# A change to a kernel

A Trainium2 kernel in raw Bass. Each change is traced through the code before it is run; then its result is given, and at the end why.

## The inputs

The reference program's inputs, by name, type and shape:

~~~text
x: float32 [32, 64, 512]
ctx_4096: float32 [32, 64, 512]
L0_xattn_Wq: float32 [512, 4096]
L0_xattn_bq: float32 [4096]
L0_xattn_Wkv: float32 [512, 2048]
L0_xattn_bkv: float32 [2048]
L0_xattn_Wo: float32 [4096, 512]
L0_xattn_bo: float32 [512]
L0_ffn_W: float32 [512, 512]
L0_ffn_mask: bool [512, 512]
~~~

## The kernel

This version passes the check below. Parts that the changes do not touch are left out, as marked.

~~~python
from contextlib import ExitStack
import concourse.bass as bass
from concourse import mybir
F32 = mybir.dt.float32
F32R = mybir.dt.float32r
U8 = mybir.dt.uint8
ALU = mybir.AluOpType
ACT = mybir.ActivationFunctionType
AX_X = mybir.AxisListType.X
P = 128
EPS = 1e-5
def xattn_ffn(nc, x, ctxT, wq, bqkv, wkv, wo, bo, ffn_wT, ffn_maskT, out):
    TOKENS, D = x.shape
    NKV, HD, NB = bqkv.shape
    GQ = NB - 2
    L = 64
    KT = D // P
    HALVES = 2
    HT = TOKENS // HALVES
    GT = 512
    NG = HT // GT
    NT = GT // P
    HN = HT // P
    STEPS = NKV * NG
    KVW = NKV * HD
    SCALE = float(HD) ** -0.5
    FFN_ORDER = [0, 2, 3, 1]
    assert HD == P and HALVES == 2 and NG == 2 and NT == 4 and KT == 4 and GQ == 4 and D == GQ * HD
    with ExitStack() as ctx:
        def sb(name, shape, dt=F32):
            return ctx.enter_context(nc.sbuf_tensor(name, shape, dt))
        def sem(name):
            return ctx.enter_context(nc.semaphore(name))
        xT_hi = sb("xT_hi", [P, KT, HT], F32R)
        xT_lo = sb("xT_lo", [P, KT, HT], F32R)
# ... lines 36 to 38 left out
        wq_hi = sb("wq_hi", [P, KT, GQ * HD], F32R)
        wq_lo = sb("wq_lo", [P, KT, GQ * HD], F32R)
        wkv_hi = sb("wkv_hi", [P, 2, KT, HD], F32R)
        wkv_lo = sb("wkv_lo", [P, 2, KT, HD], F32R)
        wo_hi = sb("wo_hi", [P, GQ, D], F32R)
        wo_lo = sb("wo_lo", [P, GQ, D], F32R)
# ... lines 45 to 55 left out
        q_hi = sb("q_hi", [P, GT // L, GQ, L], F32R)
        q_lo = sb("q_lo", [P, GT // L, GQ, L], F32R)
        k_parts = sb("k_parts", [P, GT // L, 2, L], F32R)
        v_hi = sb("v_hi", [P, NT, HD], F32R)
        v_lo = sb("v_lo", [P, NT, HD], F32R)
        probs = sb("probs", [P, 2, 8, L])
        vT = probs[:, 0, :, :].rearrange("p x m -> p (x m)")
        pT_hi = sb("pT_hi", [P, NT, 2 * P], F32R)
        pT_lo = sb("pT_lo", [P, NT, 2 * P], F32R)
        o_hi = sb("o_hi", [P, NT, GQ, 2, L], F32R)
        o_lo = sb("o_lo", [P, NT, GQ, 2, L], F32R)
        row_max = sb("row_max", [P, 16])
        row_sum = sb("row_sum", [P, 16])
        row_inv = sb("row_inv", [P, 16])
        stats = sb("stats", [P, NT, 6])
        mean, gap, var, root, guess, square, rstd = [
            sb(n, [P, NT]) for n in ("mean", "gap", "var", "root", "guess", "square", "rstd")]
        ps01 = ctx.enter_context(nc.psum_tensor("ps01", [P, 2, 512], F32))
        ps = [ctx.enter_context(nc.psum_tensor(f"ps{b}", [P, 512], F32)) for b in range(2, 6)]
        ps67 = ctx.enter_context(nc.psum_tensor("ps67", [P, 2, 512], F32))
        def bank(b):
            return ps01[:, b, :] if b < 2 else ps67[:, b - 6, :] if b >= 6 else ps[b - 2][:, :]
        B_K, B_Q, B_O, B_VT, B_V = 2, [3, 4, 2, 3], [6, 7, 0, 1], 5, 4
        S_BANKS, B_Y, B_X = [ps01, ps67], [5, 2, 3, 4], [6, 7, 5, 4]
        B_F = [2, 3, 0, 1]
        qkv_loaded, qkv_hi_done, qkv_ready = sem("qkv_loaded"), sem("qkv_hi_done"), sem("qkv_ready")
        wo_loaded, wo_hi_done, wo_ready = sem("wo_loaded"), sem("wo_hi_done"), sem("wo_ready")
        kv_loaded, bias_set = sem("kv_loaded"), sem("bias_set")
        kv_ready = sem("kv_ready")
        ffn_loaded, ffn_masked = sem("ffn_loaded"), sem("ffn_masked")
        ffn_hi_done, ffn_ready = sem("ffn_hi_done"), sem("ffn_ready")
# ... lines 87 to 93 left out
        xn_done, xT_mm, xT_hi_done, xT_ready = sem("xn_done"), sem("xT_mm"), sem("xT_hi_done"), sem("xT_ready")
        k_mm, k_hi_done, k_ready = sem("k_mm"), sem("k_hi_done"), sem("k_ready")
        q_mm, q_hi_done, q_ready = sem("q_mm"), sem("q_hi_done"), sem("q_ready")
        vT_mm, vT_done = sem("vT_mm"), sem("vT_done")
        v_mm, v_hi_done, v_ready = sem("v_mm"), sem("v_hi_done"), sem("v_ready")
        s_mm, term_out, summed = sem("s_mm"), sem("term_out"), sem("summed")
        max_done, shifted = sem("max_done"), sem("shifted")
        exp_done, sum_done, inv_done = sem("exp_done"), sem("sum_done"), sem("inv_done")
        probs_ready = sem("probs_ready")
        pT_mm, pT_hi_done, pT_ready = sem("pT_mm"), sem("pT_hi_done"), sem("pT_ready")
        o_mm, o_hi_done, o_ready = sem("o_mm"), sem("o_hi_done"), sem("o_ready")
        y_mm, y_left = sem("y_mm"), sem("y_left")
# ... lines 106 to 113 left out
        def f32(ap):
            return ap.bitcast(F32)
        def score_term(i, term):
            return S_BANKS[i][:, :, :].rearrange("p i (x two m) -> p (i x) two m", two=2, m=L)[:, :, term, :]
        def acc_group(n):
            return acc[:, n * NT:(n + 1) * NT, :]
        def rest(r):
            u = FFN_ORDER[r - 4]
            return wo_stage[:, :, :] if u < NG else acc_group(u - NG)
        def place(r):
            return r % 2
# ... lines 125 to 127 left out
            def load_qkv(g, half):
                if not (isinstance(g, int) and half * NKV + g == 0):
                    sp.wait_ge(qkv_ready, half * NKV + g)
                sp.dma_start(wkv_stage[:, 0, :, :], wk_heads[g]).then_inc(kv_loaded, 16)
                sp.dma_start(wkv_stage[:, 1, :, :], wv_heads[g]).then_inc(kv_loaded, 16)
                sp.dma_start(bias_stage[:, :], bqkv[g]).then_inc(kv_loaded, 16)
                sp.dma_start(wq_stage[:, :, :], wq_heads[g]).then_inc(qkv_loaded, 16)
            def load_wo(g, half):
                if not (isinstance(g, int) and half * NKV + g == 0):
                    sp.wait_ge(wo_ready, half * NKV + g)
                sp.dma_start(wo_stage[:, :, :], wo_heads[g]).then_inc(wo_loaded, 16)
            def load_x(r):
                if r:
                    sp.wait_ge(xT_mm, r * NT)
                sp.dma_start(x_stage[:, :, :], x_groups[r]).then_inc(x_loaded, 16)
            def load_ctx(r):
                for k in range(KT):
                    c = r * KT + k
                    if c >= 2:
                        sp.wait_ge(ctx_ready, c - 1)
                    sp.dma_start(ctx_stage[:, c % 2, :], ctx_tiles[k, r]).then_inc(ctx_loaded[c % 2], 16)
            def load_acc(r):
                if r >= NG:
                    sp.wait_ge(y_left, NT + (STEPS - NG + (r - NG) + 1) * NT)
                    sp.dma_start(out_groups[r - NG], acc_group(r - NG)).then_inc(spilled, 16)
                    sp.wait_ge(spilled, 16 * (r - NG + 1))
                sp.dma_start(acc_group(r % NG), x_groups[r]).then_inc(acc_loaded, 16)
# ... lines 155 to 190 left out
        def _(pool):
            pool.dma_start(bo_all[:, :], bo.broadcast_to([P, D])).then_inc(bo_loaded, 16)
            nc.gpsimd.memset(ident[:, :], 0.0).then_inc(ident_zero, 1)
            pool.wait_ge(ident_zero, 1)
            nc.gpsimd.affine_select(out=ident[:, :], in_=ident[:, :], compare_op=ALU.not_equal, fill=1.0,
                                    base=0, pattern=[[-1, P]], channel_multiplier=1).then_inc(ident_ready, 1)
            def kv_parts(G):
                pool.wait_ge(qkv_hi_done, G * 2 + 1)
                nc.gpsimd.tensor_tensor(wkv_lo[:, :, :, :], wkv_stage[:, :, :, :], f32(wkv_hi[:, :, :, :]),
                                        ALU.subtract).then_inc(kv_ready, 1)
            def q_parts(G):
                pool.wait_ge(qkv_hi_done, G * 2 + 2)
                nc.gpsimd.tensor_tensor(wq_lo[:, :, :], wq_stage[:, :, :], f32(wq_hi[:, :, :]),
                                        ALU.subtract).then_inc(qkv_ready, 1)
            def wo_parts(G):
                pool.wait_ge(wo_hi_done, G + 1)
                nc.gpsimd.tensor_tensor(wo_lo[:, :, :], wo_stage[:, :, :], f32(wo_hi[:, :, :]),
                                        ALU.subtract).then_inc(wo_ready, 1)
            def ctx_parts(r, tiles=range(KT)):
                for k in tiles:
                    c = r * KT + k
                    t = slice(place(r) * GT, (place(r) + 1) * GT)
                    pool.wait_ge(ctx_hi_done, c + 1)
                    nc.gpsimd.tensor_tensor(cT_lo[:, k, t], ctx_stage[:, c % 2, :], f32(cT_hi[:, k, t]),
                                            ALU.subtract).then_inc(ctx_ready, 1)
            def acc_parts(r):
                pool.wait_ge(acc_loaded, 16 * (r + 1))
                for t in range((r % NG) * NT, (r % NG) * NT + NT):
                    last = nc.gpsimd.tensor_tensor(acc[:, t, :], acc[:, t, :], bo_all[:, :], ALU.add)
                last.then_inc(acc_ready, 1)
            kv_parts(0)
            ctx_parts(0)
            q_parts(0)
            pool.wait_ge(bo_loaded, 16)
            acc_parts(0)
            ctx_parts(1)
            for half in range(HALVES):
                if half:
                    ctx_parts(2, (0, 1))
                    kv_parts(half * NKV)
                    ctx_parts(2, (2, 3))
                    q_parts(half * NKV)
                    acc_parts(2)
                    ctx_parts(3)
                wo_parts(half * NKV)
                acc_parts(2 * half + 1)
                with pool.Fori(1, NKV) as g:
                    kv_parts(half * NKV + g)
                    q_parts(half * NKV + g)
                    wo_parts(half * NKV + g)
            pool.wait_ge(ffn_hi_done, 1)
            nc.gpsimd.tensor_tensor(wq_lo[:, :, :], wq_stage[:, :, :], f32(wq_hi[:, :, :]),
                                    ALU.subtract).then_inc(ffn_ready, 1)
        @block.scalar
        def _(act):
            def copy(o, i, bias=0.0):
                return nc.scalar.activation(o, i, ACT.Identity, bias=bias)
            def kv_hi_parts(G):
                act.wait_ge(kv_loaded, G * 48 + 48)
                copy(bias_now[:, :], bias_stage[:, :]).then_inc(bias_set, 1)
                copy(wkv_hi[:, :, :, :], wkv_stage[:, :, :, :]).then_inc(qkv_hi_done, 1)
            def wq_hi_part(G):
                act.wait_ge(qkv_loaded, G * 16 + 16)
                copy(wq_hi[:, :, :], wq_stage[:, :, :]).then_inc(qkv_hi_done, 1)
            def wo_hi_part(G):
                act.wait_ge(wo_loaded, G * 16 + 16)
                copy(wo_hi[:, :, :], wo_stage[:, :, :]).then_inc(wo_hi_done, 1)
            def ctx_hi_parts(r, tiles=range(KT)):
                for k in tiles:
                    c = r * KT + k
                    act.wait_ge(ctx_loaded[c % 2], 16 * (c // 2 + 1))
                    copy(cT_hi[:, k, place(r) * GT:(place(r) + 1) * GT], ctx_stage[:, c % 2, :]).then_inc(ctx_hi_done, 1)
            def roots(r):
                act.wait_ge(var_done, r + 1)
                nc.scalar.activation(root[:, :], var[:, :], ACT.Sqrt).then_inc(root_done, 1)
            def xT_hi_parts(r):
                for j in range(NT):
                    act.wait_ge(xT_mm, r * NT + (j + 1))
                    t = place(r) * NT + j
                    copy(xT_hi[:, :, t * P:(t + 1) * P],
                         bank(B_X[j]).rearrange("p (k t) -> p k t", k=KT)).then_inc(xT_hi_done, 1)
            def k_hi_part(S, G, n):
                act.wait_ge(k_mm, S + 1)
                if n == 0:
                    act.wait_ge(bias_set, G + 1)
                copy(k_parts[:, :, 0, :], bank(B_K).rearrange("p (b l) -> p b l", l=L),
                     bias_now[:, GQ:GQ + 1]).then_inc(k_hi_done, 1)
            def q_hi_part(S, h):
                act.wait_ge(q_mm, S * GQ + (h + 1))
                copy(q_hi[:, :, h, :], bank(B_Q[h]).rearrange("p (b l) -> p b l", l=L),
                     bias_now[:, h:h + 1]).then_inc(q_hi_done, 1)
            def vT_part(S):
                act.wait_ge(vT_mm, S + 1)
                copy(vT, bank(B_VT), bias_now[:, GQ + 1:GQ + 2]).then_inc(vT_done, 1)
            def v_hi_part(S):
                act.wait_ge(v_mm, S + 1)
                copy(v_hi[:, :, :], bank(B_V).rearrange("p (t d) -> p t d", d=HD)).then_inc(v_hi_done, 1)
            def score_terms(S):
                for i in range(2):
                    act.wait_ge(s_mm, S * 2 + (i + 1))
                    copy(probs[:, i, :, :], score_term(i, 1)).then_inc(term_out, 1)
            def exps(S):
                for i in range(2):
                    act.wait_ge(shifted, S * 2 + (i + 1))
                    nc.scalar.activation(probs[:, i, :, :], probs[:, i, :, :], ACT.Exp, scale=SCALE).then_inc(exp_done, 1)
            def pT_hi_parts(S):
                for i in range(2):
                    act.wait_ge(pT_mm, S * 2 + (i + 1))
                    copy(pT_hi[:, 2 * i:2 * i + 2, :], ps01[:, i, :].rearrange("p (t q) -> p t q", t=2)).then_inc(pT_hi_done, 1)
            def step(S, G, n, more=True, refill=None):
                if more:
                    k_hi_part(S + 1, G + 1, 1 - n)
                    q_hi_part(S + 1, 0)
                    q_hi_part(S + 1, 1)
                if n == 0:
                    wo_hi_part(G)
                for i in range(4):
                    r, b = i // 2, i % 2
                    act.wait_ge(o_mm, S * 4 + (i + 1))
                    copy(o_hi[:, 2 * r:2 * r + 2, :, b, :].rearrange("p t h l -> p (t h) l"),
                         bank(B_O[i]).rearrange("p (x l) -> p x l", l=L)).then_inc(o_hi_done, 1)
                if refill is not None:
                    if refill < 4:
                        ctx_hi_parts(refill, (0, 1))
                    roots(refill)
                if more:
                    vT_part(S + 1)
                    q_hi_part(S + 1, 2)
                    q_hi_part(S + 1, 3)
                    v_hi_part(S + 1)
                    score_terms(S + 1)
                    exps(S + 1)
                    if n == 0 and (refill is None or refill < 4):
                        kv_hi_parts(G + 1)
                    if refill is not None and refill < 4:
                        ctx_hi_parts(refill, (2, 3))
                    if n == 0 and (refill is None or refill < 4):
                        wq_hi_part(G + 1)
                    pT_hi_parts(S + 1)
                if refill is not None:
                    xT_hi_parts(refill)
            kv_hi_parts(0)
            ctx_hi_parts(0)
            wq_hi_part(0)
            roots(0)
            k_hi_part(0, 0, 0)
            vT_part(0)
            v_hi_part(0)
            xT_hi_parts(0)
            for h in range(GQ):
                q_hi_part(0, h)
            roots(1)
            score_terms(0)
            exps(0)
            ctx_hi_parts(1)
            pT_hi_parts(0)
            xT_hi_parts(1)
            for half in range(HALVES):
                S0, G0 = half * STEPS, half * NKV
                with act.Fori(0, NKV - 1) as g:
# ... lines 351 to 353 left out
                if half:
                    act.wait_ge(ffn_masked, 1)
                    copy(wq_hi[:, :, :], wq_stage[:, :, :]).then_inc(ffn_hi_done, 1)
                step(S0 + (STEPS - 1), G0 + (NKV - 1), 1, more=(half == 0), refill=2 * half + 3)
            for r in (6, 7):
# ... lines 359 to 361 left out
        def _(dve):
            def low(o, psum, hi, bias=None):
                if bias is None:
                    return nc.vector.tensor_tensor(o, psum, f32(hi), ALU.subtract)
                return nc.vector.scalar_tensor_tensor(out=o, in0=psum, scalar=bias, in1=f32(hi),
                                                      op0=ALU.add, op1=ALU.subtract)
            def norm_input(r):
                return x_stage[:, :, :] if r < 4 else rest(r)
            def norm_stats(r):
                if r < 4:
                    dve.wait_ge(x_loaded, 16 * (r + 1))
                elif FFN_ORDER[r - 4] < NG:
                    dve.wait_ge(rest_loaded, 16 if r == 4 else 32)
                else:
                    dve.wait_ge(y_left, NT + (2 * STEPS - 2 + FFN_ORDER[r - 4] - NG + 1) * NT)
                for j in range(NT):
                    last = nc.vector.bn_stats(stats[:, j, :], norm_input(r)[:, j, :])
                last.then_inc(stats_done, 1)
                dve.wait_ge(stats_done, r + 1)
                nc.vector.tensor_tensor(mean[:, :], stats[:, :, 1], stats[:, :, 4], ALU.add)
                nc.vector.tensor_tensor(gap[:, :], stats[:, :, 1], stats[:, :, 4], ALU.subtract)
                nc.vector.tensor_tensor(var[:, :], stats[:, :, 2], stats[:, :, 5], ALU.add).then_inc(aggr_done, 1)
                dve.wait_ge(aggr_done, r * 2 + 1)
                nc.vector.tensor_scalar(mean[:, :], mean[:, :], 0.5, None, ALU.mult)
                nc.vector.tensor_tensor(gap[:, :], gap[:, :], gap[:, :], ALU.mult)
                nc.vector.tensor_scalar(var[:, :], var[:, :], 1.0 / D, EPS, ALU.mult, ALU.add).then_inc(aggr_done, 1)
                dve.wait_ge(aggr_done, r * 2 + 2)
                nc.vector.scalar_tensor_tensor(out=var[:, :], in0=gap[:, :], scalar=0.25, in1=var[:, :],
                                               op0=ALU.mult, op1=ALU.add).then_inc(var_done, 1)
            def normed(r):
                dve.wait_ge(root_done, r + 1)
                nc.vector.reciprocal(guess[:, :], root[:, :]).then_inc(newton, 1)
                dve.wait_ge(newton, r * 4 + 1)
                nc.vector.tensor_tensor(square[:, :], guess[:, :], guess[:, :], ALU.mult).then_inc(newton, 1)
                dve.wait_ge(newton, r * 4 + 2)
                nc.vector.tensor_tensor(square[:, :], square[:, :], var[:, :], ALU.mult).then_inc(newton, 1)
                dve.wait_ge(newton, r * 4 + 3)
                nc.vector.tensor_scalar(square[:, :], square[:, :], -0.5, 1.5, ALU.mult, ALU.add).then_inc(newton, 1)
                dve.wait_ge(newton, r * 4 + 4)
                nc.vector.tensor_tensor(rstd[:, :], guess[:, :], square[:, :], ALU.mult).then_inc(rstd_done, 1)
                dve.wait_ge(rstd_done, r + 1)
                for j in range(NT):
                    nc.vector.tensor_scalar(x_stage[:, j, :], norm_input(r)[:, j, :], mean[:, j:j + 1],
                                            rstd[:, j:j + 1], ALU.subtract, ALU.mult).then_inc(xn_done, 1)
            def xT_lo_parts(r):
                for j in range(NT):
                    dve.wait_ge(xT_hi_done, r * NT + (j + 1))
                    t = place(r) * NT + j
                    low(xT_lo[:, :, t * P:(t + 1) * P], bank(B_X[j]).rearrange("p (k t) -> p k t", k=KT),
                        xT_hi[:, :, t * P:(t + 1) * P]).then_inc(xT_ready, 1)
            def k_lo_part(S):
                dve.wait_ge(k_hi_done, S + 1)
                low(k_parts[:, :, 1, :], bank(B_K).rearrange("p (b l) -> p b l", l=L), k_parts[:, :, 0, :],
                    bias_now[:, GQ:GQ + 1]).then_inc(k_ready, 1)
            def q_lo_part(S, h):
                dve.wait_ge(q_hi_done, S * GQ + (h + 1))
                low(q_lo[:, :, h, :], bank(B_Q[h]).rearrange("p (b l) -> p b l", l=L),
                    q_hi[:, :, h, :], bias_now[:, h:h + 1]).then_inc(q_ready, 1)
            def v_lo_part(S):
                dve.wait_ge(v_hi_done, S + 1)
                low(v_lo[:, :, :], bank(B_V).rearrange("p (t d) -> p t d", d=HD), v_hi[:, :, :]).then_inc(v_ready, 1)
            def softmax(S):
                for i in range(2):
                    dve.wait_ge(term_out, S * 2 + (i + 1))
                    nc.vector.tensor_tensor(probs[:, i, :, :], score_term(i, 0), probs[:, i, :, :],
                                            ALU.add).then_inc(summed, 1)
                    dve.wait_ge(summed, S * 2 + (i + 1))
                    nc.vector.tensor_reduce(row_max[:, 8 * i:8 * i + 8], probs[:, i, :, :], AX_X,
                                            ALU.max).then_inc(max_done, 1)
                for i in range(2):
                    dve.wait_ge(max_done, S * 2 + (i + 1))
                    nc.vector.tensor_tensor(probs[:, i, :, :], probs[:, i, :, :],
                                            row_max[:, 8 * i:8 * i + 8].unsqueeze(2).broadcast_to([P, 8, L]),
                                            ALU.subtract).then_inc(shifted, 1)
                for i in range(2):
                    dve.wait_ge(exp_done, S * 2 + (i + 1))
                    last = nc.vector.tensor_reduce(row_sum[:, 8 * i:8 * i + 8], probs[:, i, :, :], AX_X, ALU.add)
                last.then_inc(sum_done, 1)
                dve.wait_ge(sum_done, S + 1)
                nc.vector.reciprocal(row_inv[:, :], row_sum[:, :]).then_inc(inv_done, 1)
                dve.wait_ge(inv_done, S + 1)
                for i in range(2):
                    nc.vector.tensor_tensor(probs[:, i, :, :], probs[:, i, :, :],
                                            row_inv[:, 8 * i:8 * i + 8].unsqueeze(2).broadcast_to([P, 8, L]),
                                            ALU.mult).then_inc(probs_ready, 1)
            def pT_lo_parts(S):
                for i in range(2):
                    dve.wait_ge(pT_hi_done, S * 2 + (i + 1))
                    low(pT_lo[:, 2 * i:2 * i + 2, :], ps01[:, i, :].rearrange("p (t q) -> p t q", t=2),
                        pT_hi[:, 2 * i:2 * i + 2, :]).then_inc(pT_ready, 1)
            def step(S, half, n, more=True, refill=None):
                if more:
                    k_lo_part(S + 1)
                    q_lo_part(S + 1, 0)
                    q_lo_part(S + 1, 1)
                for i in range(4):
                    r, b = i // 2, i % 2
                    dve.wait_ge(o_hi_done, S * 4 + (i + 1))
                    low(o_lo[:, 2 * r:2 * r + 2, :, b, :].rearrange("p t h l -> p (t h) l"),
                        bank(B_O[i]).rearrange("p (x l) -> p x l", l=L),
                        o_hi[:, 2 * r:2 * r + 2, :, b, :].rearrange("p t h l -> p (t h) l")).then_inc(o_ready, 1)
                if refill is not None:
                    norm_stats(refill)
                if more:
                    q_lo_part(S + 1, 2)
                    q_lo_part(S + 1, 3)
                    v_lo_part(S + 1)
                    softmax(S + 1)
                if refill is not None:
                    normed(refill)
                dve.wait_ge(acc_ready, half * NG + n + 1)
                for j in range(NT):
                    t = n * NT + j
                    dve.wait_ge(y_mm, S * NT + (j + 1))
                    nc.vector.tensor_tensor(acc[:, t, :], bank(B_Y[j]), acc[:, t, :], ALU.add).then_inc(y_left, 1)
                if more:
                    pT_lo_parts(S + 1)
                if refill is not None:
                    xT_lo_parts(refill)
            def ffn_sums(r):
                for j in range(NT):
                    dve.wait_ge(f_mm, (r - 4) * NT + (j + 1))
                    nc.vector.tensor_tensor(rest(r)[:, j, :], bank(B_F[j]), rest(r)[:, j, :], ALU.add).then_inc(f_added, 1)
            nc.vector.memset(gap[:, :], 0.0).then_inc(y_left, NT)
            norm_stats(0)
            normed(0)
            k_lo_part(0)
            v_lo_part(0)
            xT_lo_parts(0)
            q_lo_part(0, 0)
            q_lo_part(0, 1)
            q_lo_part(0, 2)
            norm_stats(1)
            q_lo_part(0, 3)
            softmax(0)
            normed(1)
            pT_lo_parts(0)
            xT_lo_parts(1)
            for half in range(HALVES):
                S0 = half * STEPS
                with dve.Fori(0, NKV - 1) as g:
# ... lines 503 to 505 left out
                if half:
                    dve.wait_ge(ffn_loaded, 32)
                    nc.vector.tensor_tensor(wq_stage[:, :, :], wq_stage[:, :, :], mask_stage, ALU.mult).then_inc(ffn_masked, 1)
                step(S0 + (STEPS - 1), half, 1, more=(half == 0), refill=2 * half + 3)
            norm_stats(6)
# ... lines 511 to 515 left out
            normed(7)
            ffn_sums(6)
            xT_lo_parts(7)
            ffn_sums(7)
        @block.tensor
        def _(pe):
            def product(o, pairs):
                for n, ((a_hi, a_lo), (b_hi, b_lo)) in enumerate(pairs):
                    nc.tensor.matmul(o, a_hi, b_hi, start=(n == 0), stop=False)
                    nc.tensor.matmul(o, a_hi, b_lo, start=False, stop=False)
                    mm = nc.tensor.matmul(o, a_lo, b_hi, start=False, stop=(n == len(pairs) - 1))
                return mm
            def turn_x(r):
                for j in range(NT):
                    pe.wait_ge(xn_done, r * NT + (j + 1))
                    for k in range(KT):
                        mm = nc.tensor.transpose(bank(B_X[j])[:, k * P:(k + 1) * P], x_stage[:, j, k * P:(k + 1) * P],
                                                 ident[:, :])
                    mm.then_inc(xT_mm, 1)
            def proj_k(n):
                t = slice(n * GT, (n + 1) * GT)
                product(bank(B_K), [((wkv_hi[:, 0, k, :], wkv_lo[:, 0, k, :]), (cT_hi[:, k, t], cT_lo[:, k, t]))
                                    for k in range(KT)]).then_inc(k_mm, 1)
            def proj_v(n):
                t = slice(n * GT, (n + 1) * GT)
                product(bank(B_VT), [((wkv_hi[:, 1, k, :], wkv_lo[:, 1, k, :]), (cT_hi[:, k, t], cT_lo[:, k, t]))
                                     for k in range(KT)]).then_inc(vT_mm, 1)
            def turn_v(S):
                pe.wait_ge(vT_done, S + 1)
                for j in range(NT):
                    mm = nc.tensor.transpose(bank(B_V)[:, j * P:(j + 1) * P], vT[:, j * P:(j + 1) * P], ident[:, :])
                mm.then_inc(v_mm, 1)
            def proj_q(n, h):
                t = slice(n * GT, (n + 1) * GT)
                product(bank(B_Q[h]), [((wq_hi[:, k, h * HD:(h + 1) * HD], wq_lo[:, k, h * HD:(h + 1) * HD]),
                                        (xT_hi[:, k, t], xT_lo[:, k, t])) for k in range(KT)]).then_inc(q_mm, 1)
            def scores(S):
                for i in range(2):
                    for c in range(8):
                        b, hp = 4 * i + 2 * (c // 4) + c % 2, (c // 2) % 2
                        o = S_BANKS[i][:, c // 4, (c % 4) * 2 * L:(c % 4 + 1) * 2 * L]
                        heads = slice(2 * hp, 2 * hp + 2)
                        nc.tensor.matmul(o, q_hi[:, b, heads, :].rearrange("p h l -> p (h l)"),
                                         k_parts[:, b, :, :].rearrange("p i m -> p (i m)"),
                                         start=True, stop=False, skip_group_check=True)
                        mm = nc.tensor.matmul(o[:, 0:L], q_lo[:, b, heads, :].rearrange("p h l -> p (h l)"),
                                              k_parts[:, b, 0, :], start=False, stop=True, skip_group_check=True)
                    mm.then_inc(s_mm, 1)
            def turn_probs(S):
                for i in range(2):
                    pe.wait_ge(probs_ready, S * 2 + (i + 1))
                    for c in range(4):
                        mm = nc.tensor.transpose(ps01[:, i, c * P:(c + 1) * P],
                                                 probs[:, i, 2 * c:2 * c + 2, :].rearrange("p b m -> p (b m)"),
                                                 ident[:, :])
                    mm.then_inc(pT_mm, 1)
            def attend(r):
                for j in (2 * r, 2 * r + 1):
                    for a, w in ((v_hi, pT_hi), (v_hi, pT_lo), (v_lo, pT_hi)):
                        for b in range(2):
                            o = bank(B_O[2 * r + b])[:, (j % 2) * 256:(j % 2) * 256 + 256]
                            mm = nc.tensor.matmul(o, a[b * L:(b + 1) * L, j, :], w[b * L:(b + 1) * L, j, :],
                                                  start=(a is v_hi and w is pT_hi), stop=(a is v_lo))
                            if j % 2 == 1 and a is v_lo:
                                mm.then_inc(o_mm, 1)
            def project_out():
                for j in range(NT):
                    product(bank(B_Y[j]), [((o_hi[:, j, h, :, :].rearrange("p b l -> p (b l)"),
                                             o_lo[:, j, h, :, :].rearrange("p b l -> p (b l)")),
                                            (wo_hi[:, h, :], wo_lo[:, h, :])) for h in range(GQ)]).then_inc(y_mm, 1)
            def step(S, G, half, n, more=True, refill=None):
                if more:
                    m = 1 - n
                    last = n == 1 and refill is not None
                    filled = 2 * half + 1 if m else 2 * half + 2 if last else 2 * half
                    if m == 0:
                        pe.wait_ge(kv_ready, G + 2)
                    pe.wait_ge(ctx_ready, (filled + 1) * KT)
                    pe.wait_ge(y_left, S * NT + 2)
                    proj_k(m)
                    pe.wait_ge(y_left, S * NT + 4)
                    if m == 0:
                        pe.wait_ge(qkv_ready, G + 2)
                    pe.wait_ge(xT_ready, (filled + 1) * NT)
                    proj_q(m, 0)
                    proj_q(m, 1)
                else:
                    pe.wait_ge(xT_ready, refill * NT)
                pe.wait_ge(pT_ready, S * 2 + 2)
                pe.wait_ge(v_ready, S + 1)
                attend(0)
                attend(1)
                if more:
                    proj_v(m)
                    pe.wait_ge(k_ready, S + 2)
                    proj_q(m, 2)
                    pe.wait_ge(q_ready, S * GQ + (GQ + 2))
                    proj_q(m, 3)
                    turn_v(S + 1)
                pe.wait_ge(o_ready, S * 4 + 4)
                if more:
                    pe.wait_ge(q_ready, S * GQ + 2 * GQ)
                    scores(S + 1)
                    pe.wait_ge(v_ready, S + 2)
                if n == 0:
                    pe.wait_ge(wo_ready, G + 1)
                project_out()
                if more:
                    turn_probs(S + 1)
                if refill is not None:
                    pe.wait_ge(y_left, S * NT + 2 * NT)
                    turn_x(refill)
            def ffn(r):
                pe.wait_ge(xT_ready, (r + 1) * NT)
                for j in range(NT):
                    if r > 4:
                        pe.wait_ge(f_added, (r - 5) * NT + j + 1)
                    t = slice((place(r) * NT + j) * P, (place(r) * NT + j + 1) * P)
                    product(bank(B_F[j]), [((xT_hi[:, k, t], xT_lo[:, k, t]), (wq_hi[:, k, :], wq_lo[:, k, :]))
                                           for k in range(KT)]).then_inc(f_mm, 1)
            pe.wait_ge(ident_ready, 1)
            pe.wait_ge(kv_ready, 1)
            pe.wait_ge(ctx_ready, KT)
            proj_k(0)
            proj_v(0)
            turn_v(0)
            pe.wait_ge(v_ready, 1)
            turn_x(0)
            pe.wait_ge(qkv_ready, 1)
            pe.wait_ge(xT_ready, NT)
            proj_q(0, 0)
            proj_q(0, 1)
            pe.wait_ge(k_ready, 1)
            proj_q(0, 2)
            pe.wait_ge(q_ready, 1)
            proj_q(0, 3)
            pe.wait_ge(q_ready, GQ)
            scores(0)
            turn_probs(0)
            turn_x(1)
            for half in range(HALVES):
                S0, G0 = half * STEPS, half * NKV
                with pe.Fori(0, NKV - 1) as g:
                    step(S0 + g * NG, G0 + g, half, 0)
# ... lines 660 to 669 left out
def kernel(x, ctx_4096, L0_xattn_Wq, L0_xattn_bq, L0_xattn_Wkv, L0_xattn_bkv, L0_xattn_Wo, L0_xattn_bo,
# ... lines 671 to 674 left out
    B, S, D = x.shape
    HD = 128
    heads = np.asarray(L0_xattn_bq).reshape(8, 4, HD)
# ... lines 678 to 691 left out
    args = {n: nc.dram_tensor(n, a.shape, mybir.dt.from_np(a.dtype), kind="ExternalInput").ap() for n, a in arrays.items()}
    out = nc.dram_tensor("out", (B * S, D), F32, kind="ExternalOutput").ap()
# ... lines 694 to 697 left out
~~~

## The check

Each version is built for the chip and then run in the instruction-level simulator with its race detector on. The run must end, and the outputs must be finite and agree with the reference within bounds. A version can fail by a data race, a semaphore race, a deadlock, NaN or inf, wrong values, a read of memory that it has not written, or a refusal by the build. The simulator fills memory that was never written with NaN and refuses most reads of bytes that still belong to an earlier tile.

## Change 1, to the kernel above

~~~diff
--- before.py
+++ after.py
@@ -59,7 +59,7 @@
         v_hi = sb("v_hi", [P, NT, HD], F32R)
         v_lo = sb("v_lo", [P, NT, HD], F32R)
         probs = sb("probs", [P, 2, 8, L])
-        vT = probs[:, 0, :, :].rearrange("p x m -> p (x m)")
+        vT = probs[:, 1, :, :].rearrange("p x m -> p (x m)")
         pT_hi = sb("pT_hi", [P, NT, 2 * P], F32R)
         pT_lo = sb("pT_lo", [P, NT, 2 * P], F32R)
         o_hi = sb("o_hi", [P, NT, GQ, 2, L], F32R)
@@ -75,8 +75,8 @@
         ps67 = ctx.enter_context(nc.psum_tensor("ps67", [P, 2, 512], F32))
         def bank(b):
             return ps01[:, b, :] if b < 2 else ps67[:, b - 6, :] if b >= 6 else ps[b - 2][:, :]
-        B_K, B_Q, B_O, B_VT, B_V = 2, [3, 4, 2, 3], [6, 7, 0, 1], 5, 4
-        S_BANKS, B_Y, B_X = [ps01, ps67], [5, 2, 3, 4], [6, 7, 5, 4]
+        B_K, B_Q, B_O, B_VT, B_V = 2, [3, 4, 5, 2], [6, 7, 0, 1], 3, 4
+        S_BANKS, B_Y, B_T, B_X = [ps67, ps01], [5, 2, 3, 4], [6, 0], [7, 1, 5, 4]
         B_F = [2, 3, 0, 1]
         qkv_loaded, qkv_hi_done, qkv_ready = sem("qkv_loaded"), sem("qkv_hi_done"), sem("qkv_ready")
         wo_loaded, wo_hi_done, wo_ready = sem("wo_loaded"), sem("wo_hi_done"), sem("wo_ready")
@@ -285,18 +285,23 @@
             def v_hi_part(S):
                 act.wait_ge(v_mm, S + 1)
                 copy(v_hi[:, :, :], bank(B_V).rearrange("p (t d) -> p t d", d=HD)).then_inc(v_hi_done, 1)
-            def score_terms(S):
-                for i in range(2):
-                    act.wait_ge(s_mm, S * 2 + (i + 1))
-                    copy(probs[:, i, :, :], score_term(i, 1)).then_inc(term_out, 1)
-            def exps(S):
-                for i in range(2):
-                    act.wait_ge(shifted, S * 2 + (i + 1))
-                    nc.scalar.activation(probs[:, i, :, :], probs[:, i, :, :], ACT.Exp, scale=SCALE).then_inc(exp_done, 1)
+            def score_term_out(S, i):
+                act.wait_ge(s_mm, S * 2 + (i + 1))
+                copy(probs[:, i, :, :], score_term(i, 1)).then_inc(term_out, 1)
+            def exps(S, i):
+                act.wait_ge(shifted, S * 2 + (i + 1))
+                nc.scalar.activation(probs[:, i, :, :], probs[:, i, :, :], ACT.Exp, scale=SCALE).then_inc(exp_done, 1)
+            def values_and_exps(S):
+                score_term_out(S, 0)
+                vT_part(S)
+                exps(S, 0)
+                v_hi_part(S)
+                score_term_out(S, 1)
+                exps(S, 1)
             def pT_hi_parts(S):
                 for i in range(2):
                     act.wait_ge(pT_mm, S * 2 + (i + 1))
-                    copy(pT_hi[:, 2 * i:2 * i + 2, :], ps01[:, i, :].rearrange("p (t q) -> p t q", t=2)).then_inc(pT_hi_done, 1)
+                    copy(pT_hi[:, :, i * P:(i + 1) * P], bank(B_T[i]).rearrange("p (t q) -> p t q", q=P)).then_inc(pT_hi_done, 1)
             def step(S, G, n, more=True, refill=None):
                 if more:
                     k_hi_part(S + 1, G + 1, 1 - n)
@@ -314,12 +319,9 @@
                         ctx_hi_parts(refill, (0, 1))
                     roots(refill)
                 if more:
-                    vT_part(S + 1)
                     q_hi_part(S + 1, 2)
                     q_hi_part(S + 1, 3)
-                    v_hi_part(S + 1)
-                    score_terms(S + 1)
-                    exps(S + 1)
+                    values_and_exps(S + 1)
                     if n == 0 and (refill is None or refill < 4):
                         kv_hi_parts(G + 1)
                     if refill is not None and refill < 4:
@@ -334,14 +336,11 @@
             wq_hi_part(0)
             roots(0)
             k_hi_part(0, 0, 0)
-            vT_part(0)
-            v_hi_part(0)
             xT_hi_parts(0)
             for h in range(GQ):
                 q_hi_part(0, h)
+            values_and_exps(0)
             roots(1)
-            score_terms(0)
-            exps(0)
             ctx_hi_parts(1)
             pT_hi_parts(0)
             xT_hi_parts(1)
@@ -420,35 +419,30 @@
             def v_lo_part(S):
                 dve.wait_ge(v_hi_done, S + 1)
                 low(v_lo[:, :, :], bank(B_V).rearrange("p (t d) -> p t d", d=HD), v_hi[:, :, :]).then_inc(v_ready, 1)
-            def softmax(S):
-                for i in range(2):
-                    dve.wait_ge(term_out, S * 2 + (i + 1))
-                    nc.vector.tensor_tensor(probs[:, i, :, :], score_term(i, 0), probs[:, i, :, :],
-                                            ALU.add).then_inc(summed, 1)
-                    dve.wait_ge(summed, S * 2 + (i + 1))
-                    nc.vector.tensor_reduce(row_max[:, 8 * i:8 * i + 8], probs[:, i, :, :], AX_X,
-                                            ALU.max).then_inc(max_done, 1)
-                for i in range(2):
-                    dve.wait_ge(max_done, S * 2 + (i + 1))
-                    nc.vector.tensor_tensor(probs[:, i, :, :], probs[:, i, :, :],
-                                            row_max[:, 8 * i:8 * i + 8].unsqueeze(2).broadcast_to([P, 8, L]),
-                                            ALU.subtract).then_inc(shifted, 1)
-                for i in range(2):
-                    dve.wait_ge(exp_done, S * 2 + (i + 1))
-                    last = nc.vector.tensor_reduce(row_sum[:, 8 * i:8 * i + 8], probs[:, i, :, :], AX_X, ALU.add)
-                last.then_inc(sum_done, 1)
-                dve.wait_ge(sum_done, S + 1)
-                nc.vector.reciprocal(row_inv[:, :], row_sum[:, :]).then_inc(inv_done, 1)
-                dve.wait_ge(inv_done, S + 1)
-                for i in range(2):
-                    nc.vector.tensor_tensor(probs[:, i, :, :], probs[:, i, :, :],
-                                            row_inv[:, 8 * i:8 * i + 8].unsqueeze(2).broadcast_to([P, 8, L]),
-                                            ALU.mult).then_inc(probs_ready, 1)
+            def softmax(S, i):
+                rows = slice(8 * i, 8 * i + 8)
+                n = S * 2 + (i + 1)
+                dve.wait_ge(term_out, n)
+                nc.vector.tensor_tensor(probs[:, i, :, :], score_term(i, 0), probs[:, i, :, :], ALU.add).then_inc(summed, 1)
+                dve.wait_ge(summed, n)
+                nc.vector.tensor_reduce(row_max[:, rows], probs[:, i, :, :], AX_X, ALU.max).then_inc(max_done, 1)
+                dve.wait_ge(max_done, n)
+                nc.vector.tensor_tensor(probs[:, i, :, :], probs[:, i, :, :],
+                                        row_max[:, rows].unsqueeze(2).broadcast_to([P, 8, L]),
+                                        ALU.subtract).then_inc(shifted, 1)
+                dve.wait_ge(exp_done, n)
+                nc.vector.tensor_reduce(row_sum[:, rows], probs[:, i, :, :], AX_X, ALU.add).then_inc(sum_done, 1)
+                dve.wait_ge(sum_done, n)
+                nc.vector.reciprocal(row_inv[:, rows], row_sum[:, rows]).then_inc(inv_done, 1)
+                dve.wait_ge(inv_done, n)
+                nc.vector.tensor_tensor(probs[:, i, :, :], probs[:, i, :, :],
+                                        row_inv[:, rows].unsqueeze(2).broadcast_to([P, 8, L]),
+                                        ALU.mult).then_inc(probs_ready, 1)
             def pT_lo_parts(S):
                 for i in range(2):
                     dve.wait_ge(pT_hi_done, S * 2 + (i + 1))
-                    low(pT_lo[:, 2 * i:2 * i + 2, :], ps01[:, i, :].rearrange("p (t q) -> p t q", t=2),
-                        pT_hi[:, 2 * i:2 * i + 2, :]).then_inc(pT_ready, 1)
+                    low(pT_lo[:, :, i * P:(i + 1) * P], bank(B_T[i]).rearrange("p (t q) -> p t q", q=P),
+                        pT_hi[:, :, i * P:(i + 1) * P]).then_inc(pT_ready, 1)
             def step(S, half, n, more=True, refill=None):
                 if more:
                     k_lo_part(S + 1)
@@ -465,8 +459,9 @@
                 if more:
                     q_lo_part(S + 1, 2)
                     q_lo_part(S + 1, 3)
+                    softmax(S + 1, 0)
                     v_lo_part(S + 1)
-                    softmax(S + 1)
+                    softmax(S + 1, 1)
                 if refill is not None:
                     normed(refill)
                 dve.wait_ge(acc_ready, half * NG + n + 1)
@@ -486,14 +481,13 @@
             norm_stats(0)
             normed(0)
             k_lo_part(0)
+            xT_lo_parts(0)
+            for h in range(GQ):
+                q_lo_part(0, h)
+            softmax(0, 0)
             v_lo_part(0)
-            xT_lo_parts(0)
-            q_lo_part(0, 0)
-            q_lo_part(0, 1)
-            q_lo_part(0, 2)
+            softmax(0, 1)
             norm_stats(1)
-            q_lo_part(0, 3)
-            softmax(0)
             normed(1)
             pT_lo_parts(0)
             xT_lo_parts(1)
@@ -519,11 +513,14 @@
             ffn_sums(7)
         @block.tensor
         def _(pe):
-            def product(o, pairs):
+            def product(o, pairs, between=None):
+                last = 3 * len(pairs) - 1
                 for n, ((a_hi, a_lo), (b_hi, b_lo)) in enumerate(pairs):
-                    nc.tensor.matmul(o, a_hi, b_hi, start=(n == 0), stop=False)
-                    nc.tensor.matmul(o, a_hi, b_lo, start=False, stop=False)
-                    mm = nc.tensor.matmul(o, a_lo, b_hi, start=False, stop=(n == len(pairs) - 1))
+                    for i, (a, b) in enumerate(((a_hi, b_hi), (a_hi, b_lo), (a_lo, b_hi))):
+                        mm = nc.tensor.matmul(o, a, b, start=(3 * n + i == 0), stop=(3 * n + i == last),
+                                              skip_group_check=between is not None)
+                        if between is not None and 3 * n + i < last:
+                            between(3 * n + i)
                 return mm
             def turn_x(r):
                 for j in range(NT):
@@ -536,36 +533,37 @@
                 t = slice(n * GT, (n + 1) * GT)
                 product(bank(B_K), [((wkv_hi[:, 0, k, :], wkv_lo[:, 0, k, :]), (cT_hi[:, k, t], cT_lo[:, k, t]))
                                     for k in range(KT)]).then_inc(k_mm, 1)
-            def proj_v(n):
+            def proj_q(n, h, between=None):
+                t = slice(n * GT, (n + 1) * GT)
+                product(bank(B_Q[h]), [((wq_hi[:, k, h * HD:(h + 1) * HD], wq_lo[:, k, h * HD:(h + 1) * HD]),
+                                        (xT_hi[:, k, t], xT_lo[:, k, t])) for k in range(KT)], between).then_inc(q_mm, 1)
+            def proj_v(n, between):
                 t = slice(n * GT, (n + 1) * GT)
                 product(bank(B_VT), [((wkv_hi[:, 1, k, :], wkv_lo[:, 1, k, :]), (cT_hi[:, k, t], cT_lo[:, k, t]))
-                                     for k in range(KT)]).then_inc(vT_mm, 1)
+                                     for k in range(KT)], between).then_inc(vT_mm, 1)
             def turn_v(S):
                 pe.wait_ge(vT_done, S + 1)
                 for j in range(NT):
                     mm = nc.tensor.transpose(bank(B_V)[:, j * P:(j + 1) * P], vT[:, j * P:(j + 1) * P], ident[:, :])
                 mm.then_inc(v_mm, 1)
-            def proj_q(n, h):
-                t = slice(n * GT, (n + 1) * GT)
-                product(bank(B_Q[h]), [((wq_hi[:, k, h * HD:(h + 1) * HD], wq_lo[:, k, h * HD:(h + 1) * HD]),
-                                        (xT_hi[:, k, t], xT_lo[:, k, t])) for k in range(KT)]).then_inc(q_mm, 1)
-            def scores(S):
-                for i in range(2):
-                    for c in range(8):
-                        b, hp = 4 * i + 2 * (c // 4) + c % 2, (c // 2) % 2
-                        o = S_BANKS[i][:, c // 4, (c % 4) * 2 * L:(c % 4 + 1) * 2 * L]
-                        heads = slice(2 * hp, 2 * hp + 2)
-                        nc.tensor.matmul(o, q_hi[:, b, heads, :].rearrange("p h l -> p (h l)"),
-                                         k_parts[:, b, :, :].rearrange("p i m -> p (i m)"),
-                                         start=True, stop=False, skip_group_check=True)
-                        mm = nc.tensor.matmul(o[:, 0:L], q_lo[:, b, heads, :].rearrange("p h l -> p (h l)"),
-                                              k_parts[:, b, 0, :], start=False, stop=True, skip_group_check=True)
-                    mm.then_inc(s_mm, 1)
+            def score(i, m):
+                b = m // 2
+                o = S_BANKS[i][:, b // 4, (b % 4) * 2 * L:(b % 4 + 1) * 2 * L]
+                heads = slice(2 * i, 2 * i + 2)
+                if m % 2 == 0:
+                    nc.tensor.matmul(o, q_hi[:, b, heads, :].rearrange("p h l -> p (h l)"),
+                                     k_parts[:, b, :, :].rearrange("p i m -> p (i m)"),
+                                     start=True, stop=False, skip_group_check=True)
+                else:
+                    mm = nc.tensor.matmul(o[:, 0:L], q_lo[:, b, heads, :].rearrange("p h l -> p (h l)"),
+                                          k_parts[:, b, 0, :], start=False, stop=True, skip_group_check=True)
+                    if m == 15:
+                        mm.then_inc(s_mm, 1)
             def turn_probs(S):
                 for i in range(2):
                     pe.wait_ge(probs_ready, S * 2 + (i + 1))
-                    for c in range(4):
-                        mm = nc.tensor.transpose(ps01[:, i, c * P:(c + 1) * P],
+                    for c in range(NT):
+                        mm = nc.tensor.transpose(bank(B_T[i])[:, c * P:(c + 1) * P],
                                                  probs[:, i, 2 * c:2 * c + 2, :].rearrange("p b m -> p (b m)"),
                                                  ident[:, :])
                     mm.then_inc(pT_mm, 1)
@@ -578,11 +576,33 @@
                                                   start=(a is v_hi and w is pT_hi), stop=(a is v_lo))
                             if j % 2 == 1 and a is v_lo:
                                 mm.then_inc(o_mm, 1)
-            def project_out():
-                for j in range(NT):
+            def project_out(values, between=None):
+                for j in range(NT):
+                    if j == NT - 1 and between is not None:
+                        pe.wait_ge(v_ready, values)
                     product(bank(B_Y[j]), [((o_hi[:, j, h, :, :].rearrange("p b l -> p (b l)"),
                                              o_lo[:, j, h, :, :].rearrange("p b l -> p (b l)")),
-                                            (wo_hi[:, h, :], wo_lo[:, h, :])) for h in range(GQ)]).then_inc(y_mm, 1)
+                                            (wo_hi[:, h, :], wo_lo[:, h, :])) for h in range(GQ)],
+                            between if j == 0 else None).then_inc(y_mm, 1)
+            def under_q(S):
+                def between(n):
+                    score(0, n)
+                return between
+            def under_v(S):
+                def between(n):
+                    if n < 5:
+                        score(0, 11 + n)
+                    elif n == 5:
+                        pe.wait_ge(q_ready, (S + 1) * GQ)
+                    else:
+                        score(1, n - 6)
+                return between
+            def under_y(S):
+                def between(n):
+                    if n == 2:
+                        turn_v(S)
+                    score(1, 5 + n)
+                return between
             def step(S, G, half, n, more=True, refill=None):
                 if more:
                     m = 1 - n
@@ -606,22 +626,22 @@
                 attend(0)
                 attend(1)
                 if more:
-                    proj_v(m)
+                    proj_q(m, 2)
                     pe.wait_ge(k_ready, S + 2)
-                    proj_q(m, 2)
                     pe.wait_ge(q_ready, S * GQ + (GQ + 2))
-                    proj_q(m, 3)
-                    turn_v(S + 1)
-                pe.wait_ge(o_ready, S * 4 + 4)
-                if more:
-                    pe.wait_ge(q_ready, S * GQ + 2 * GQ)
-                    scores(S + 1)
-                    pe.wait_ge(v_ready, S + 2)
+                    pe.wait_ge(o_ready, S * 4 + 2)
+                    proj_q(m, 3, under_q(S + 1))
+                    pe.wait_ge(o_ready, S * 4 + 4)
+                    proj_v(m, under_v(S + 1))
+                else:
+                    pe.wait_ge(o_ready, S * 4 + 4)
                 if n == 0:
                     pe.wait_ge(wo_ready, G + 1)
-                project_out()
                 if more:
+                    project_out(S + 2, under_y(S + 1))
                     turn_probs(S + 1)
+                else:
+                    project_out(S + 1)
                 if refill is not None:
                     pe.wait_ge(y_left, S * NT + 2 * NT)
                     turn_x(refill)
@@ -637,20 +657,18 @@
             pe.wait_ge(kv_ready, 1)
             pe.wait_ge(ctx_ready, KT)
             proj_k(0)
-            proj_v(0)
-            turn_v(0)
-            pe.wait_ge(v_ready, 1)
             turn_x(0)
             pe.wait_ge(qkv_ready, 1)
             pe.wait_ge(xT_ready, NT)
             proj_q(0, 0)
             proj_q(0, 1)
+            proj_q(0, 2)
             pe.wait_ge(k_ready, 1)
-            proj_q(0, 2)
-            pe.wait_ge(q_ready, 1)
-            proj_q(0, 3)
-            pe.wait_ge(q_ready, GQ)
-            scores(0)
+            pe.wait_ge(q_ready, 2)
+            proj_q(0, 3, under_q(0))
+            proj_v(0, under_v(0))
+            for n in range(11):
+                under_y(0)(n)
             turn_probs(0)
             turn_x(1)
             for half in range(HALVES):
~~~

### Trace

1. The diff in order.
 - vT moves from probs[:,0] to probs[:,1].
 - Banks: B_Q=[3,4,5,2], B_VT=3, S_BANKS=[ps67,ps01], new B_T=[6,0], B_X=[7,1,5,4].
 - ACT: score_term_out, exps and values_and_exps replace vT/v_hi/score_terms/exps; pT_hi is indexed by head pair and reads B_T.
 - DVE: softmax per half i, with v_lo between halves; pT_lo uses B_T.
 - PE: product takes `between`; score(i,m) is interleaved under proj_q 3, proj_v and project_out; turn_v sits inside under_y; step waits and the prologue are reordered.

2. Score indexing. Half i is now the head pair `slice(2*i, 2*i+2)`, b=m//2 runs 0..7. Output is S_BANKS[i][:, b//4, (b%4)*128...], 4x128=512 per bank. score_term flattens "(x two m)" to x=b, so probs[:,i,b,:] has rows (h,l) on partitions. turn_probs transposes probs[:, i, 2c:2c+2], giving partitions (b in pair, m), columns (h,l) for heads 2i,2i+1, at c*128. pT_hi[:, :, i*P:(i+1)*P] therefore holds token tile c, pair i. attend reads w[b*64.., j, :], 256 columns = 4 heads x 64; o_hi unpacks "(t h) l". Layout agrees.

3. Interleave counts. KT=4 gives 12 matmuls, last=11, between called for n=0..10: 11 calls. under_q: score(0,0..10). under_v: n=0..4 gives score(0,11..15), n=5 waits, n=6..10 gives score(1,0..4). under_y: GQ=4, again 11 calls, score(1,5..15). 16 and 16. m=15 increments s_mm once per half: 2 per step, as ACT expects.

4. Accumulation bits. Does an interleaved start clear another group? The Trainium skill's PSUM page says first_mm clears the has_written bits of the whole bank by quadrant, so groups here, which each start and span all quadrants, must be in different banks or closed. Score 0 uses banks 6,7, proj_q 3 uses bank 2, proj_v bank 3; score 1 uses banks 0,1, project_out j=0 bank 5. Disjoint. Within a score bank, the pair for b (start, then q_lo add) finishes before the next b starts, since m even and odd are consecutive. Closes. In under_y, turn_v writes bank 4 while bank 5 is open: disjoint.

5. Bank 2: K, then Q3. proj_q 3 into bank 2 needs k_lo done: `pe.wait_ge(k_ready, S + 2)` precedes. Bank 3: Q0, then VT: proj_v needs q_lo 0 done. The wait before is q_ready >= S*GQ+GQ+2, i.e. heads 0 and 1 of S+1. Closes. Bank 4: Q1, then V at turn_v: covered by the same wait. Bank 5: Q2, then Y0: under_v waits q_ready >= (S+1+1)*GQ with argument S+1; the expression is `(S + 1) * GQ` inside under_v(S) called with S+1, so (S+2)*GQ, all four heads. project_out comes after. Y1 into bank 2 follows Q3 read: same wait. Y2 into bank 3 after VT read: turn_v waited vT_done in under_y at j=0. Y3 into bank 4 after V read: `pe.wait_ge(v_ready, values)` with S+2 at j=3. Closes.

6. proj_q 2 into bank 5 (step S): bank 5 last held Y0 of step S-1, read by DVE add 1. `y_left, S*NT+4` counts the initial NT, so all four adds of step S-1. B_X[2]=5, B_X[3]=4 after refill: xT_ready waited `(filled+1)*NT`. Is the filled count right right after the refill of r? Step 0 with n=1, refill 2 in half 0 (last): filled=2, xT_ready 12, before proj_q 0. But proj_k into bank 2 is not an X bank. For a refill at n=0 the next m=1... filled=2*half+1 covers prologue r=1. The refill steps at NKV-1: step n=0 has refill 2*half+2, placing tile 2 in place 0; next step n=1 has last=True, filled=2*half+2, waits its xT_ready. Then refill 3 at n=1, next step in half 1 n=0: m=1, filled=3, waits 16. Closes.

7. Banks 6,7,0,1: O versus scores. attend writes 6,7,0,1 in order. Score 0 in 6,7 needs o_lo 0,1 read: `o_ready, S*4+2` before proj_q 3. Score 1 in 0,1 needs `o_ready, S*4+4` before proj_v. Closes. turn_probs(0) into bank 6 while ACT and DVE read scores from 6,7: probs_ready for i=0 follows the sum of both terms, by then read. turn_probs(1) into bank 0 after probs_ready i=1, which follows reads of ps01. turn_x into 7 and 1: bank 7 score half 0 read, bank 1 half 1 read, by turn_probs's waits. attend of the next step waits pT_ready 2 (banks 6,0 read), and 7,1 (X) by xT_ready: in the step after refill, waited before. In the no-more step, `xT_ready, refill*NT`: refill=5, 20, i.e. tiles 0..4. Closes. Prologue: turn_x(0) uses 7,1,5,4; proj_q 1 in bank 4, 2 in 5 after xT_ready NT. turn_x(1) into 5 and 4: bank 5 Q2 read (q_ready under_v), bank 4 V: was v_lo read? In the prologue `project_out` does not run, so `wait_ge(v_ready, ...)` is absent. But probs_ready for i=1 is incremented on DVE after v_lo_part(0), and softmax(0,1) waits term_out 2 only. Issue order on DVE puts v_lo earlier; the page states VectorE's queue is strict FIFO and a same-engine semaphore

8. That point continued. v_lo increments v_ready at its completion; the later probs_ready wait is met only after several later DVE instructions in the same in-order queue completed, including waits on their own semaphores. Same-engine completion order is supported by the FIFO, and the passing code relied on the same form for B_X versus k_lo through q_ready counts (cumulative). Bank 4 also has turn_x(1) gated by xn_done from normed(1), later still on DVE. Closes on FIFO.

9. vT in probs[:,1]. ACT writes vT after score_term_out(S,0). Earlier readers of probs[:,1]: turn_probs(S-1) i=1 on PE, before the matmuls giving s_mm of S. For vT_part(S) the wait is vT_mm S+1, on PE after turn_probs(S-1). Closes. The reader turn_v(S) must finish before score_term_out(S,1) overwrites: v_hi_part waits v_mm first on ACT. Closes. score_term_out(S,0) writes probs[:,0] after s_mm, later than turn_probs. Closes.

10. Deadlock walk. ACT in values_and_exps: s_mm 1, vT_mm, shifted 1, v_mm, s_mm 2, shifted 2. PE: under_v n=4 gives s_mm 1; n=5 waits q_ready for all heads: ACT q_hi 2,3 precede values_and_exps; DVE q_lo 2,3 precede softmax. Good. Proj_v end gives vT_mm, independent of ACT. under_y n=2 waits vT_done: ACT vT_part needs s_mm 1 and vT_mm only. Then v_mm; ACT exps(0) needs shifted from DVE softmax 0, which needs term_out 1. DVE softmax 0 then exp_done 1, given by ACT before v_hi. v_lo waits v_hi_done, ACT after v_mm. PE continues score 1 to s_mm 2 at n=10, no further wait. y_left: DVE adds after softmax 1, PE project_out j=3 waits v_ready S+2: DVE v_lo precedes softmax 1. No cycle. q_hi 3 is gated by proj_q 3, which waits o_ready S*4+2; ACT o_hi precedes q_hi 2. k_hi, q 0,1 precede o. o_hi 3,4 come before q_hi 2. Fine.
 With refill, ACT runs ctx_hi(0,1), roots before q_hi 2; roots waits var_done, DVE norm_stats before q_lo 2. For refill r<4, x_loaded needs xT_mm r*NT, earlier turn_x. Fine.
 Prologue: ACT's roots(1) now follows values_and_exps(0), and DVE's norm_stats(1) follows softmax(0,1); consistent. PE under_y(0) has no DVE wait: its one wait, `vT_done`, is on ACT. ACT ctx_hi_parts(1) waits nothing from PE. wo_ready: wo_hi at n=0 precedes o on ACT. kv_hi_parts(G+1) overwrites bias_now and wkv_hi: proj_v(S+1) is done by vT_mm, seen on ACT; DVE's q_lo and k_lo bias reads of S+1 must be done. exps(S+1,1) waits shifted, later on DVE. wkv_lo written on Pool after qkv_hi_done, hence after. wq_hi rewritten likewise after proj_q. Fine.

11. K/q operand timing. score(0,0) needs heads 0,1 q_lo and k_ready: both waited. Score 1 needs heads 2,3: waited at n=5. In turn, k_parts and q_hi of S+1 are overwritten by k_hi(S+2), gated by k_mm, whose PE matmuls follow all scores. q_hi overwritten similarly. Score 1 ends inside project_out j=0, before proj_k. Closes. v_hi overwritten while attend(S-1) reads? v_hi(S) follows v_mm, PE after attend. pT likewise. row_sum and row_max halves are private by i.

12. Semaphore form. sum_done and inv_done now count 2 per step, waited at S*2+i+1: matches. under_v receives S as a loop expression, arithmetic only. FFN banks 2,3,0,1: first ffn follows step's y; bank 7/1 X reads. turn_x(6)/(7) and ffn calls lie in left-out lines (660-669). ffn j=3 writes bank 1 and B_X[1] is now bank 1, formerly only 6,7,5,4. ffn(r) waits xT_ready (r+1)*NT, so r's own transpose is read; if turn_x(r+1) is issued before ffn(r), its bank 1 is written by turn_x(7) and then by ffn(6) j=3 with only xT_ready of 6 waited.

13. That ordering, tested with the printed lines. DVE's tail prints normed(7), ffn_sums(6), xT_lo_parts(7), ffn_sums(7). DVE runs ffn_sums(6) before xT_lo_parts(7), so ffn(6) is not made to wait for xT_ready 8*NT (that would be a cycle). If PE issues turn_x(7) before ffn(6), ACT and DVE reads of bank 1 for tile 7 race ffn(6)'s j=3 write, or data is overwritten; xT_lo(7) on DVE waits behind ffn_sums(6), which needs that very write, so the overwrite would be certain. If PE issues ffn(6) first, turn_x(7) j=1 writes bank 1 after ffn(6) j=3, whose reader ffn_sums(6) j=3 is not waited by turn_x: xn_done of normed(7) precedes ffn_sums(6). 

14. The earlier and fully printed instance: the last step (half 1, n=1) has more=False, refill=5 and ends with turn_x(5), which puts tile 5, j=1 in bank 1. The old B_X (6,7,5,4) shared no bank with B_F (2,3,0,1); the new one shares bank 1. ffn(4) waits `xT_ready, (r + 1) * NT` = 20, and tile 5's j=1 is read by ACT and DVE under xT_ready 22. `if r > 4` skips f_added. So ffn(4) j=3 starts a group in bank 1 with no printed wait for xT_hi/xT_lo of tile 5. The call order and any extra wait are in the left-out lines; the printed function has none. The reads are likely to come first in time, but nothing printed orders them.

15. Weighing. Score layout, interleaving, softmax halves, vT aliasing and waits in the steady loop close. The fault met first is bank 1, shared by B_X[1] and B_F[3] at the tail: a PE write beside ACT and DVE reads of the same bank and quadrants, unordered by the printed waits, and repeated for tiles 6 and 7 (step 13). The forecast is a data race on that PSUM bank; a left-out wait around the ffn calls is the only route to a pass.

Verdict before the run: it fails with a data race (chance of passing: 23 in 100).

### Result

The version failed with a data race.

~~~text
PsumBankConflict: PSUM bank conflict (core 0): PE WRITE(ps01) and the earlier Activation READ(ps01) both use PSUM bank 1, partitions 0-31, and nothing orders them: the earlier instruction is Activation instruction #653 and engine PE is only synchronized with Activation instructions through #651.
Prior Instruction I-884 : ACT Activation wait:S[xT_mm]>=22 out=[dt.float32r@xT_hi_set+640:[[4096, 128], [1024, 4], [1, 128]]] in=[dt.float32@ps01_set+512:[[1024, 128], [1, 512]], 0, 1, 0] func=ActivationFunctionType.Identity  update:S[xT_hi_done]++1
Current Instruction I-3732 :  PE Matmult out=[dt.float32@ps01_set+512:[[1024, 128], [1, 512]]] in=[dt.float32r@wq_hi_set:[[2048, 128], [1, 512]], dt.float32r@xT_hi_set+384:[[4096, 128], [1, 128]]] start_tensor_calc=True stop_tensor_calc=False tile_size=(128, 128) tile_position=(0, 0) 
~~~

## Trying a fix

Step 14 found this: Activation #653, waiting `xT_mm` >= 22, reads tile 5's j=1 from bank 1, and PE's I-3732 is ffn(4) j=3 (`xT_hi_set+384`). `B_X[1]` became 1. `B_F[3]` must leave `B_X`; bank 6 alone completes the complement for every refill.

~~~diff
--- before.py
+++ after.py
@@ -78,5 +78,5 @@
         B_K, B_Q, B_O, B_VT, B_V = 2, [3, 4, 5, 2], [6, 7, 0, 1], 3, 4
         S_BANKS, B_Y, B_T, B_X = [ps67, ps01], [5, 2, 3, 4], [6, 0], [7, 1, 5, 4]
-        B_F = [2, 3, 0, 1]
+        B_F = [2, 3, 0, 6]
         qkv_loaded, qkv_hi_done, qkv_ready = sem("qkv_loaded"), sem("qkv_hi_done"), sem("qkv_ready")
         wo_loaded, wo_hi_done, wo_ready = sem("wo_loaded"), sem("wo_hi_done"), sem("wo_ready")
~~~

`B_F` and `B_X` now split the eight banks, so neither order of `ffn` and `turn_x` can collide. Bank 6's last users are `attend`, read out before `o_ready` reaches S*4+4, and `turn_probs`, read out before `pT_ready` is met; both waits precede the final `project_out`. Reuse between `ffn` calls still waits `f_added`, and no count changes. The remaining risk is a later fault in the tail that this stop hid. Chance of passing: 93 in 100.

The patched version passed the check.

The run confirms that the patched version passes the whole check, so no later fault was hidden; it was not run on a chip. The patch cures the fault: the feed-forward product uses a bank that no transposed input takes, at any refill. It adds no wait and gives up no overlap and no part of the change. This one hunk was tested alone. `B_F[3]` did not have to change for this fault: a wait in `ffn(4)` before j=3 for `xT_ready` 22 would also order the two accesses, and was not run. The argument for bank 6 rests on PE calling `ffn` after the final `step`, and those calls are left out.

## Why change 1 failed

The deciding rule is that two engines may use one PSUM bank and quadrant only in a fixed order; it comes from the message and from the Trainium skill's PSUM page, by which an overlap raises `PSUM_COLLISION` and corrupts reads. Before the change, `B_X` and `B_F` were disjoint, which protected the same `ffn` lines. A chip has the same missing order; whether the accesses would overlap in time was not run.

The trace in hindsight. Step 14 decided it.

False: step 6, "n=1, refill 2 in half 0": the printed n=1 call passes `2*half+3`, so 3. Step 7, "waits term_out 2 only": `softmax(0, 1)` also waits `summed`, `max_done`, `exp_done`, `sum_done` and `inv_done` at 2. Step 8, "the passing code relied on the same form for B_X versus k_lo": `B_K` is 2 and the old `B_X` was 6, 7, 5, 4. Step 12, "only xT_ready of 6 waited": `ffn(6)` at j=3 also waits `f_added` 8. Step 10, "independent of ACT": `proj_v` holds the `q_ready` wait of `under_v` at n=5, which needs `q_hi_part` on ACT; those copies precede `values_and_exps`, so no cycle follows. Step 14, "fully printed": the PE calls of `step` with a refill and of `ffn` are left out. Step 14, "read by ACT and DVE under xT_ready 22": ACT waits `xT_mm` 22 and DVE waits `xT_hi_done` 22; `xT_ready` reaches 22 only when the DVE read is done.

Steps 12 to 14 rest on unprinted PE call order, which the message settles for step 14. The tile 7 fault of steps 12 and 13 was not run, and the patched version lacks it because bank 6 is not in `B_X`.

To carry over. When a change renumbers PSUM banks for one stage, compare the new list with the bank list of every stage that overlaps it, including tail stages the diff leaves alone, and check which waits there relied on the lists being disjoint.
